# Pacing the indirect DMAs on the GpSimd queue: the pair-weight scatter and the per-edge row gather

A Trainium2 kernel in raw Bass, reviewed for correctness before it was run.

## The reference

~~~python
import numpy as np
import jax
import jax.numpy as jnp
def _softmax(x, axis=-1):
    return jax.nn.softmax(x, axis=axis)
def _gelu(x):
    return jax.nn.gelu(x, approximate=True)
def _silu(x):
    return jax.nn.silu(x)
def _sigmoid(x):
    return jax.nn.sigmoid(x)
def _layernorm(x, axis=-1, eps=1e-05):
    m = jnp.mean(x, axis=axis, keepdims=True)
    v = jnp.var(x, axis=axis, keepdims=True)
    return (x - m) / jnp.sqrt(v + eps)
def _scatter_add(tgt, idx, src, axis=0):
    return tgt.at[idx].add(src)
def _segment_sum(src, seg, n):
    return jax.ops.segment_sum(src, seg, n)
kernel_name = 'mk_gnn_ffn_d1_gnn_r8_dd4e93'
def setup_inputs(seed: int=0):
    np.random.seed(seed)
    _w = jnp.asarray
    def _rec_inputs():
        import jax
        import jax.numpy as jnp
        _gk = jax.random.key(seed)
        x = -0.0003713 + 1 * jax.random.normal(jax.random.fold_in(_gk, 1), (6250, 256), jnp.float32)
        src = jax.random.randint(jax.random.fold_in(_gk, 2), (100000,), 0, 6250, jnp.int32)
        dst = jax.random.randint(jax.random.fold_in(_gk, 3), (100000,), 0, 6250, jnp.int32)
        _o = jnp.argsort(dst, stable=True)
        src = src[_o]
        dst = dst[_o]
        edge_weight = jax.random.uniform(jax.random.fold_in(_gk, 12), (100000,), jnp.float32, 0.0, 0.999999)
        return (x, src, dst, edge_weight)
    x, src, dst, edge_weight = _rec_inputs()
    def _L0_gnn_setup():
        import jax, jax.numpy as jnp
        import numpy as np
        N = 6250
        D = 256
        E = 200000
        BN_EPS = 1e-05
        def gcn_conv(x, src, dst, w, W, b, n):
            xw = x @ W
            deg = jax.ops.segment_sum(w, dst, num_segments=n)
            dinv = jnp.where(deg > 0, jax.lax.rsqrt(deg), 0.0)
            norm = dinv[src] * w * dinv[dst]
            out = jax.ops.segment_sum(xw[src] * norm[:, None], dst, num_segments=n)
            return out + b
        key = jax.random.key(seed)
        ks = jax.random.split(key, 9)
        x = jax.random.normal(ks[0], (N, D), dtype=jnp.float32)
        edge_index = jax.random.randint(ks[1], (2, E), 0, N, dtype=jnp.int64)
        edge_weight = jax.random.uniform(ks[2], (E,), dtype=jnp.float32)
        s = 1.0 / np.sqrt(D)
        W1 = jax.random.uniform(ks[3], (D, D), minval=-s, maxval=s, dtype=jnp.float32)
        b1 = jnp.zeros((D,), dtype=jnp.float32)
        W2 = jax.random.uniform(ks[4], (D, D), minval=-s, maxval=s, dtype=jnp.float32)
        b2 = jnp.zeros((D,), dtype=jnp.float32)
        gamma = jnp.ones((D,), dtype=jnp.float32)
        beta = jnp.zeros((D,), dtype=jnp.float32)
        return {'x': x, 'edge_index': edge_index, 'edge_weight': edge_weight, 'W1': W1, 'b1': b1, 'W2': W2, 'b2': b2, 'gamma': gamma, 'beta': beta}
    _L0_gnn_all = _L0_gnn_setup()
    _L0_gnn_in = {k: v for k, v in _L0_gnn_all.items() if k in ('W1', 'b1', 'W2', 'b2', 'gamma', 'beta')}
    del _L0_gnn_all
    def _L0_ffn_setup():
        import jax, jax.numpy as jnp
        import numpy as np
        B, T, D, H, E = (16, 512, 256, 512, 8)
        key = jax.random.key(seed)
        ks = jax.random.split(key, 5)
        x = jax.random.normal(ks[0], (B, T, D), dtype=jnp.float32)
        gate_w = jax.random.normal(ks[1], (D, E), dtype=jnp.float32) * 0.02
        gate_b = jnp.zeros((E,), dtype=jnp.float32)
        W1 = jax.random.normal(ks[2], (E, D, H), dtype=jnp.float32) * 0.02
        b1 = jnp.zeros((E, H), dtype=jnp.float32)
        W2 = jax.random.normal(ks[3], (E, H, D), dtype=jnp.float32) * 0.02
        b2 = jnp.zeros((E, D), dtype=jnp.float32)
        return {'x': x, 'gate_w': gate_w, 'gate_b': gate_b, 'W1': W1, 'b1': b1, 'W2': W2, 'b2': b2}
    _L0_ffn_all = _L0_ffn_setup()
    _L0_ffn_in = {k: v for k, v in _L0_ffn_all.items() if k in ('gate_w', 'gate_b', 'W1', 'b1', 'W2', 'b2')}
    del _L0_ffn_all
    return {'x': x, 'src': src, 'dst': dst, 'edge_weight': edge_weight, 'L0_gnn_W1': _L0_gnn_in['W1'], 'L0_gnn_b1': _L0_gnn_in['b1'], 'L0_gnn_W2': _L0_gnn_in['W2'], 'L0_gnn_b2': _L0_gnn_in['b2'], 'L0_gnn_gamma': _L0_gnn_in['gamma'], 'L0_gnn_beta': _L0_gnn_in['beta'], 'L0_ffn_gate_w': _L0_ffn_in['gate_w'], 'L0_ffn_gate_b': _L0_ffn_in['gate_b'], 'L0_ffn_W1': _L0_ffn_in['W1'], 'L0_ffn_b1': _L0_ffn_in['b1'], 'L0_ffn_W2': _L0_ffn_in['W2'], 'L0_ffn_b2': _L0_ffn_in['b2']}
def reference(x, src, dst, edge_weight, L0_gnn_W1, L0_gnn_b1, L0_gnn_W2, L0_gnn_b2, L0_gnn_gamma, L0_gnn_beta, L0_ffn_gate_w, L0_ffn_gate_b, L0_ffn_W1, L0_ffn_b1, L0_ffn_W2, L0_ffn_b2):
    import jax
    import jax.numpy as jnp
    def _L0_gnn_ref(x, edge_index, edge_weight, W1, b1, W2, b2, gamma, beta):
        import jax, jax.numpy as jnp
        import numpy as np
        N = 6250
        D = 256
        E = 200000
        BN_EPS = 1e-05
        def gcn_conv(x, src, dst, w, W, b, n):
            xw = x @ W
            deg = jax.ops.segment_sum(w, dst, num_segments=n)
            dinv = jnp.where(deg > 0, jax.lax.rsqrt(deg), 0.0)
            norm = dinv[src] * w * dinv[dst]
            out = jax.ops.segment_sum(xw[src] * norm[:, None], dst, num_segments=n)
            return out + b
        n = x.shape[0]
        loop = jnp.arange(n, dtype=edge_index.dtype)
        src = jnp.concatenate([edge_index[0], loop])
        dst = jnp.concatenate([edge_index[1], loop])
        w = jnp.concatenate([edge_weight, jnp.ones((n,), dtype=edge_weight.dtype)])
        identity = x
        out = gcn_conv(x, src, dst, w, W1, b1, n)
        out = jax.nn.relu(out)
        out = gcn_conv(out, src, dst, w, W2, b2, n)
        mean = out.mean(axis=0)
        var = out.var(axis=0)
        out = (out - mean) * jax.lax.rsqrt(var + BN_EPS) * gamma + beta
        out = out + identity
        return jax.nn.relu(out)
    def _L0_ffn_ref(x, gate_w, gate_b, W1, b1, W2, b2):
        import jax, jax.numpy as jnp
        import numpy as np
        B, T, D, H, E = (16, 512, 256, 512, 8)
        Bb, Tt, Dd = x.shape
        Ee = gate_w.shape[1]
        xf = x.reshape(-1, Dd)
        N = xf.shape[0]
        logits = xf @ gate_w + gate_b
        probs = jax.nn.softmax(logits, axis=-1)
        top2_vals, top2_idx = jax.lax.top_k(probs, 2)
        cw = jnp.zeros((N, Ee), dtype=xf.dtype).at[jnp.arange(N)[:, None], top2_idx].add(top2_vals)
        def step(acc, params):
            w1, bb1, w2, bb2, we = params
            h = jax.nn.gelu(xf @ w1 + bb1, approximate=False)
            y = h @ w2 + bb2
            return (acc + we[:, None] * y, None)
        out, _ = jax.lax.scan(step, jnp.zeros_like(xf), (W1, b1, W2, b2, cw.T))
        return out.reshape(Bb, Tt, Dd)
    edge_index = jnp.stack([src, dst])
    x = x + _L0_gnn_ref(_layernorm(x, axis=-1), edge_index, edge_weight, L0_gnn_W1, L0_gnn_b1, L0_gnn_W2, L0_gnn_b2, L0_gnn_gamma, L0_gnn_beta)
    x = x + _L0_ffn_ref(_layernorm(x, axis=-1)[None], L0_ffn_gate_w, L0_ffn_gate_b, L0_ffn_W1, L0_ffn_b1, L0_ffn_W2, L0_ffn_b2)[0]
    return x
_drawn_inputs = setup_inputs
def setup_inputs(seed=0):
    import zlib
    import numpy as np
    out = dict(_drawn_inputs(seed))
    spreads = {'L0_gnn_b1': (0.0, 0.1),
     'L0_gnn_b2': (0.0, 0.8),
     'L0_gnn_gamma': (1.0, 0.2),
     'L0_gnn_beta': (0.0, 0.1),
     'L0_ffn_gate_b': (0.0, 0.739),
     'L0_ffn_b1': (0.0, 0.8),
     'L0_ffn_b2': (0.0, 0.538)}
    factors = {'L0_ffn_gate_w': 3.429, 'L0_ffn_W1': 4.916, 'L0_ffn_W2': 4.621}
    for name, (base, spread) in spreads.items():
        noise = np.random.default_rng([zlib.crc32(name.encode()), seed]).standard_normal(out[name].shape)
        drawn = base * np.exp(spread * noise) if base else spread * noise
        out[name] = jnp.asarray(drawn.astype(out[name].dtype))
    for name, factor in factors.items():
        out[name] = (out[name] * factor).astype(out[name].dtype)
    return out
~~~

## The kernel before

This version passed the check below.

Parts that the change does not touch are left out, as marked.

~~~python
from contextlib import ExitStack, contextmanager
import concourse.bass as bass
from concourse import mybir
F32 = mybir.dt.float32
I32 = mybir.dt.int32
BF16 = mybir.dt.bfloat16
ALU = mybir.AluOpType
ACT = mybir.ActivationFunctionType
AX_X = mybir.AxisListType.X
P = 128
CH = 7
GT = 14
OH = 8
WIN = 448
DG = 16
BG = 4
RW = 256
HALO = 48
MAXIN = 40
DQ = 7
KEY = 8192
ASLOTS = 7
XSLOTS = 8
XLEAD = 6
SLACK = 80
SCALED = 4
HOTS = 3
LN_EPS = 1e-05
BN_EPS = 1e-05
# ... lines 30 to 44 left out
def gnn_ffn(nc, x, src, dst, edge_weight, g_W1, g_b1, g_W2, g_b2, g_gamma, g_beta,
            gate_w, gate_b, e_W1, e_b1, e_W2, e_b2, out):
    N, D = x.shape
    E = src.shape[0]
    NX, _, H = e_W1.shape
    KC = D // P
    HC = H // P
    NT = -(-N // P)
    TAIL = N - (NT - 1) * P
    NP = NT * P
    NCH = NT // CH
    ET = -(-E // (P * 2 * GT)) * 2 * GT
    NG = ET // GT
    RB = -(-(ET + 2 * GT) // P)
    EC = RB * P
    EFULL = E // P // P
    EROWS = E // P - EFULL * P
    EREST = E - (EFULL * P + EROWS) * P
    NW = NP // WIN
    FT = (2 * N + NX * (P - 1)) // P
    assert NT == NCH * CH and NP == NW * WIN and EFULL == RB - 1 and ET % (2 * OH) == 0 and KC == 2
    NB = DG // BG
    DT = DG * GT
    DR = DT * P // RW
    BW = BG * P
    CELLS = NB * NP * BW
    UNITS = NB * NT
    PACE = GT * P * N // E
    GG = NG - DG
    assert NG % (2 * DQ) == 0 and DQ * GT * P <= 2 * GT * D + 2 * GT * P + ASLOTS * BG * P
    RH = HALO + RW + HALO
    HW = RW // 2
    assert HW == P
    assert NB * BG == DG and DR * RW == DT * P and DR <= P and UNITS % ASLOTS == 0 and GG % 2 == 0
    assert CELLS + DT * P < 2 ** 24 and MAXIN % 8 == 0 and MAXIN < HALO
    pairs = nc.dram_tensor("pair_weights", (CELLS + DT * P, 1), F32, kind="Internal").ap()
    y_tab = [nc.dram_tensor(f"conv{n}_rows", (NP, D), F32, kind="Internal").ap() for n in range(2)]
    rows_x = nc.dram_tensor("rows_for_experts", (NP + P, D + 4), F32, kind="Internal").ap()
    with ExitStack() as ctx:
        def sb(name, cols, dt=F32):
            return ctx.enter_context(nc.sbuf_tensor(name, [P, cols], dt))
        def sem(name):
            return ctx.enter_context(nc.semaphore(name))
        X = sb("X", NT * D)
        ACC = sb("ACC", KC * NP)
# ... lines 90 to 96 left out
        G = arena[:, 0:at]
        S = arena[:, at:at + 2 * GT * P]
# ... lines 99 to 112 left out
        LO = arena[:, at:at + 2 * OH * P]
        at += 2 * OH * P
        HI = arena[:, at:at + 2 * OH * NT]
# ... lines 116 to 147 left out
        DX = D + 4
        T8 = NT * NX
        XN = late(2 * CH * DX)
# ... lines 151 to 206 left out
        psum = ctx.enter_context(nc.psum_tensor("psum", [P, 8, 512], F32))
# ... lines 208 to 225 left out
        filled = [sem(f"filled{n}") for n in range(NB)]
        paired = [sem(f"paired{n}") for n in range(NB)]
        a_in = [sem(f"a_in{n}") for n in range(ASLOTS)]
        early_in = [sem(f"early_in{n}") for n in range(3)]
        dense_used, dense_added = sem("dense_used"), sem("dense_added")
        y_stored = [sem(f"y_stored{n}") for n in range(2)]
        gathered = [sem(f"gathered{n}") for n in range(GT)]
        s_ready, summed, added, agg_done = sem("s_ready"), sem("summed"), sem("added"), sem("agg_done")
        gen_staged, gen_turn, gen_gathered = sem("gen_staged"), sem("gen_turn"), sem("gen_gathered")
        sem_gen_chain, fast_chain = sem("gen_chain"), sem("fast_chain")
        gen_s, gen_summed, gen_added = sem("gen_s"), sem("gen_summed"), sem("gen_added")
        lin_done, lin_used = sem("lin_done"), sem("lin_used")
        src_ready = sem("src_ready")
        z_added = sem("z_added")
        sum_done, sq_ready, sq_used = sem("sum_done"), sem("sq_ready"), sem("sq_used")
        first_mean, shift_set, bn_set = sem("first_mean"), sem("shift_set"), sem("bn_set")
        ln_ready, lb_ready, lb_used = [sem(n) for n in ("ln_ready", "lb_ready", "lb_used")]
        ln2_set = sem("ln2_set")
        n_ready, n_turned, n_copied, logit_done = [sem(n) for n in ("n_ready", "n_turned", "n_copied", "logit_done")]
        lmax_set, exp_done = sem("lmax_set"), sem("exp_done")
        member_set, rank_done = sem("member_set"), sem("rank_done")
        xn_ready, choice_set, choice_in = sem("xn_ready"), sem("choice_set"), sem("choice_in")
        xn_stored = [sem(f"xn_stored{n}") for n in range(2)]
        total_set, iota7_set = sem("total_set"), sem("iota7_set")
        hot_ready, hot_used, slots_done = sem("hot_ready"), sem("hot_used"), sem("slots_done")
        hot_at, hot_place, hot_tile = sem("hot_at"), sem("hot_place"), sem("hot_tile")
        slots_set, row_weights, yb_ready = [
            sem(n) for n in ("slots_set", "row_weights", "yb_ready")]
        may_add = sem("may_add")
        added_out = [sem(f"added_out{n}") for n in range(4)]
        xs_in = [sem(f"xs_in{n}") for n in range(XSLOTS // 2)]
        w1_in = [sem(f"w1_in{n}") for n in range(4)]
        f_turned, f_copied, h_done, h_act, o_done, ys_ready = [sem(n) for n in ("f_turned", "f_copied", "h_done", "h_act", "o_done", "ys_ready")]
        LOADS = 9
        ROW_LOADS = 8
        BEFORE = (63, 0)
        assert BEFORE[0] % ASLOTS == 0 and NT % ASLOTS == 0 and (UNITS - BEFORE[0]) % ASLOTS == 0
        SETS = -(-NT // 4)
        PER_GROUP = ((5, 1), (16, 3))
        TURN_LAG = 3
        def region(q):
            return (q - BEFORE[0] // ASLOTS + 1) % 3
        def units_of(layer):
            n, plan = BEFORE[layer], []
            for g in range(GG):
                up, per = PER_GROUP[layer]
                m = min(BEFORE[layer] + (g + 1) * up // per, UNITS) - n if g < GG - 1 else UNITS - n
                plan.append((n, m))
                n += m
            return plan
        def finished(g):
            return NT if g == NG else max(0, min(NT, (PACE * g - SLACK) // P))
        def blocks_under(t):
            g = next(g for g in range(NG + 1) if finished(g) > t)
            under = [d for d in range(min(g, DG)) if PACE * d + SLACK + P > P * t]
            return under[-1] // BG + 1 if under else 0
        def finish_of(layer):
            plan = units_of(layer)
            ends = [next((k for k, (n, m) in enumerate(plan) if n + m >= (b + 1) * NT), GG - 1) for b in range(NB)]
            ends = [-1 if (b + 1) * NT <= BEFORE[layer] else e for b, e in enumerate(ends)]
            free = []
            for t in range(NT):
                g = next(g for g in range(NG + 1) if finished(g) > t)
                blocks = NB if layer == 0 else blocks_under(t)
                free.append(max(g - DG + 1, ends[blocks - 1] + 1 if blocks else 0, 0))
            order = sorted(range(NT), key=lambda t: (0 if layer == 0 else min(free[t], GG), t))
            groups, n = [], 0
            for k in range(GG):
                most = 1 if layer == 1 and n == 0 else 2 if k in ends else 4 - layer
                if layer == 1 and n == 1 and groups[-1]:
                    most = 0
                mine = []
                while n < NT and len(mine) < most and free[order[n]] <= k:
                    mine.append(n)
                    n += 1
                groups.append(mine)
            return order, groups, list(range(n, NT))
        FINISH = [finish_of(layer) for layer in range(2)]
        SLOT_CH = [(NCH + 1) // 2, NCH // 2]
        FFN_TURNS = (FT - 2) // XSLOTS
        Y_DVE = 4
        def sliding(row, at, n, step, width):
            a = row[:, at:at + 1]
            return bass.AP(a.tensor, a.offset, [a.ap[0], [step, n], [1, width]])
        def by_eights(eng, step):
            for j in range(XSLOTS):
                step(j, j)
            with eng.Fori(1, FFN_TURNS) as i:
                for u in range(XSLOTS):
                    step(i * XSLOTS + u, u)
            for j in range(XSLOTS * FFN_TURNS, FT):
                step(j, j % XSLOTS)
        def slot(n):
            return ring[:, n * D:(n + 1) * D]
        def turned(j):
            return bank((0, 1, 3, 4, 5, 6, 7)[j], D)
        def hot_parts(c):
            rows = slice(c * CH, (c + 1) * CH)
            at = hot_hi[c % HOTS].rearrange("p (n t) -> p n t", t=CH)
            node = hot_node[c % HOTS].rearrange("p (t k n) -> p t k n", t=CH, k=2)
            return rows, at, node
        def rows_of(table, c, tiles=CH):
            return table[bass.ds(c * (CH * P), tiles * P), :].rearrange("(t p) d -> p t d", p=P)
        def tile3(ap, n=CH):
            return ap.rearrange("p (t d) -> p t d", t=n)
        with nc.Block() as block:
            @block.sync
            def _(sp):
                for a, r in ((src, src_row), (dst, dst_row), (edge_weight, w_row)):
                    sp.dma_start(r[:, 0:EFULL * P].rearrange("p (b e) -> p b e", b=EFULL),
                                 a[0:EFULL * P * P].rearrange("(b p e) -> p b e", p=P, e=P)).then_inc(ld_edges, 16)
                sp.wait_ge(pads_set, 3)
                for a, r in ((src, src_row), (dst, dst_row), (edge_weight, w_row)):
                    e0 = EFULL * P * P
                    sp.dma_start(r[0:EROWS, EFULL * P:EC],
                                 a[e0:e0 + EROWS * P].rearrange("(p e) -> p e", e=P)).then_inc(ld_edges, 16)
                    sp.dma_start(r[EROWS:EROWS + 1, EFULL * P:EFULL * P + EREST],
                                 a[e0 + EROWS * P:E].rearrange("(p e) -> p e", p=1)).then_inc(ld_edges, 16)
                sp.wait_ge(pads_set, 8)
                for a, r in ((src, src_h), (dst, dst_h)):
                    rows = a[0:(DR + 1) * RW].rearrange("(p e) -> p e", e=RW)
                    sp.dma_start(r[0:DR, HALO:HALO + RW], rows[0:DR, :]).then_inc(ld_rows, 16)
                    sp.dma_start(r[0:DR, HALO + RW:RH], rows[1:DR + 1, 0:HALO]).then_inc(ld_rows, 16)
                    sp.dma_start(r[1:DR, 0:HALO], rows[0:DR - 1, RW - HALO:RW]).then_inc(ld_rows, 16)
                rows = edge_weight[0:DR * RW].rearrange("(p e) -> p e", e=RW)
                sp.dma_start(w_h[0:DR, HALO:HALO + RW], rows).then_inc(ld_rows, 16)
                sp.dma_start(w_h[0:DR - 1, HALO + RW:RH], rows[1:DR, 0:HALO]).then_inc(ld_rows, 16)
                def load_x():
                    for c in range(NCH):
                        if c < NCH - 1:
                            sp.dma_start(tile3(X[:, c * CH * D:(c + 1) * CH * D]), rows_of(x, c)).then_inc(ld_x[c], 16)
                        else:
                            t0 = (NT - 1) * D
                            sp.dma_start(tile3(X[:, c * CH * D:t0], CH - 1), rows_of(x, c, CH - 1)).then_inc(ld_x[c], 16)
                            sp.dma_start(X[0:TAIL, t0:t0 + D], x[(NT - 1) * P:N, :]).then_inc(ld_x[c], 16)
                for b in range(NB):
                    if b == 1:
                        load_x()
                    sp.dma_start(pairs[b * NP * BW:(b + 1) * NP * BW, :].rearrange("(p r c) o -> p r (c o)", p=P, c=D),
                                 zeros[:, :].unsqueeze(1).broadcast_to([P, NP * BW // (P * D), D])).then_inc(filled[b], 16)
                sp.dma_start(rows_x[NP:NP + P, 0:D], zeros[:, :]).then_inc(spare_zeroed, 16)
                sp.dma_start(rows_x[NP:NP + P, D:DX], zeros[:, 0:DX - D]).then_inc(spare_zeroed, 16)
                sp.wait_ge(flag_set, 1)
                general = sp.value_load(flag_i[0:1, 0:1], min_val=0, max_val=1)
                def load_early():
                    for q in range(BEFORE[0] // ASLOTS):
                        n = q * ASLOTS
                        if n % NT == 0:
                            sp.wait_ge(paired[n // NT], 16 * BG * GT)
                        if q >= 3:
                            sp.wait_ge(dense_used, (q - 2) * ASLOTS)
                        sp.dma_start(early_at[region(q)].rearrange("p (u c) -> p u c", c=BW),
                                     pairs[n * P * BW:(n + ASLOTS) * P * BW, :].rearrange("(u p c) o -> p u (c o)", p=P, c=BW)
                                     ).then_inc(early_in[region(q)], 16)
                def load_pairs(layer):
                    for n in range(BEFORE[layer], UNITS):
                        m = layer * UNITS + n
                        u = m % ASLOTS
                        if layer == 0 and n % NT == 0:
                            sp.wait_ge(paired[n // NT], 16 * BG * GT)
                        sp.wait_ge(dense_used, m - ASLOTS + 1)
                        sp.dma_start(A_in[:, u * BW:(u + 1) * BW],
# ... lines 388 to 401 left out
                    sp.wait_ge(dense_used, 2 * UNITS)
                sp.wait_ge(self_turned, 2 * NT)
                for n in range(2):
                    sp.wait_ge(y_stored[n], 32 * SLOT_CH[n])
                load_x()
                sp.dma_start(X[TAIL:P, (NT - 1) * D:NT * D], zeros[TAIL:P, :]).then_inc(ld_x[NCH - 1], 16)
                sp.wait_ge(agg_done, 2)
                for e in range(NX):
                    sp.dma_start(w2e[:, e * HC * D:(e + 1) * HC * D].rearrange("p (c d) -> p c d", c=HC),
                                 e_W2[e].rearrange("(c p) d -> p c d", p=P)).then_inc(ld_exp, 16)
                for c in range(NCH):
                    sp.wait_ge(lb_used, c + 1)
                    if c < NCH - 1:
                        sp.dma_start(rows_of(out, c), tile3(X[:, c * CH * D:(c + 1) * CH * D])).then_inc(total_set, 16)
                    else:
                        t0 = (NT - 1) * D
                        sp.dma_start(rows_of(out, c, CH - 1), tile3(X[:, c * CH * D:t0], CH - 1)).then_inc(total_set, 16)
                        sp.dma_start(out[(NT - 1) * P:N, :], X[0:TAIL, t0:t0 + D]).then_inc(total_set, 16)
                for c in range(NCH):
                    sp.wait_ge(xn_ready, CH * (c + 1))
                    sp.wait_ge(choice_in, c + 1)
                    r0 = (c % 2) * CH * DX
                    sp.dma_start(rows_of(rows_x, c), tile3(XN[:, r0:r0 + CH * DX])).then_inc(xn_stored[c % 2], 16)
                def first_weights(n):
                    e = sp.value_load(texp_i[0:1, n:n + 1], min_val=0, max_val=NX - 1)
                    if n >= 4:
                        sp.wait_ge(h_done, n - 3)
                    sp.dma_start(w1s[:, n % 4 * KC * H:(n % 4 + 1) * KC * H].rearrange("p (c h) -> p c h", c=KC),
                                 e_W1[bass.ds(e, 1), :, :].rearrange("e (c p) h -> p (e c) h", p=P)).then_inc(w1_in[n % 4], 16)
                sp.wait_ge(b1_turned, 2)
                for n in range(3):
                    first_weights(n)
                for n in range(3, FT):
                    first_weights(n)
                for u in range(4):
                    sp.wait_ge(added_out[u], 16 * len(range(u, FT, 4)))
            @block.gpsimd
            def _(pool):
                chain = Chain(pool, pool_chain)
                g = nc.gpsimd
                g.iota(iota[:, :], [[1, WIN]], base=0, channel_multiplier=0, allow_small_or_imprecise_dtypes=True)
                g.iota(offs[:, :], [[-WIN, NW]], base=0, channel_multiplier=0, allow_small_or_imprecise_dtypes=True)
                g.iota(rank8[:, :], [[-1, NX]], base=NX, channel_multiplier=0, allow_small_or_imprecise_dtypes=True)
                g.iota(place[:, :], [[0, 1]], base=0, channel_multiplier=1, allow_small_or_imprecise_dtypes=True)
                g.iota(spare[:, :], [[0, 1]], base=NP + P, channel_multiplier=1, allow_small_or_imprecise_dtypes=True)
                g.iota(tile_at[:, :], [[P, FT]], base=0, channel_multiplier=0, allow_small_or_imprecise_dtypes=True)
                g.memset(ident[:, :], 0.0)
                g.memset(before[:, :], 0.0)
                g.memset(ones[:, :], 1.0)
                g.iota(iota_b.rearrange("p (n t) -> p n t", t=GT), [[1, P], [0, GT]], base=0, channel_multiplier=0,
                       allow_small_or_imprecise_dtypes=True)
                chain(g.memset(not_pad[:, :], 0.0))
                g.affine_select(out=ident[:, :], in_=ident[:, :], compare_op=ALU.not_equal, fill=1.0, base=0,
                                pattern=[[-1, P]], channel_multiplier=1)
                g.affine_select(out=before[:, :], in_=before[:, :], compare_op=ALU.is_ge, fill=1.0, base=0,
                                pattern=[[-1, P]], channel_multiplier=1)
                g.iota(cell_at.rearrange("p (b k t) -> p b k t", b=NB, t=GT), [[NP * BW // P, NB], [1, BG], [0, GT]], base=0,
                       channel_multiplier=0, allow_small_or_imprecise_dtypes=True)
                g.iota(spare_at, [[P, DT]], base=0, channel_multiplier=1,
                       allow_small_or_imprecise_dtypes=True).then_inc(cells_at, 1)
                g.affine_select(out=not_pad[:, :], in_=not_pad[:, :], compare_op=ALU.is_gt, fill=-1.0, base=TAIL,
                                pattern=[[0, P]], channel_multiplier=-1).then_inc(consts_set, 1)
                def take_turn(sem_turn, n, at=0):
                    pool.wait_ge(sem_turn, n)
                    g.tensor_tensor(turns[:, at:at + 1], zeros[:, 0:1], zeros[:, 1:2], ALU.add).then_inc(sem_turn, 1)
                pool.sem_inc(gen_turn, 1)
                pool.wait_ge(pads_set, 5)
                pool.wait_ge(flag_set, 1)
                general = pool.value_load(flag_i[0:1, 0:1], min_val=0, max_val=1)
                with pool.If(general == 0):
                    for b in range(NB):
                        pool.wait_ge(filled[b], 16)
                        for h in range(2):
                            pool.wait_ge(cells_set, h + 1)
                            for r in range(b * BG * GT // 2, (b + 1) * BG * GT // 2):
                                t = h * DR + r
                                pool.indirect_dma_start(pairs, bass.IndirectOffsetOnAxis(cell_i[:, t:t + 1], 0),
                                                        cell_w[:, t:t + 1], None).then_inc(paired[b], 16)
                pool.wait_ge(src_ready, 1)
                pool.wait_ge(sc_set, 1)
                for layer in range(2):
                    for n in range(2):
                        pool.wait_ge(y_stored[n], 16 * SLOT_CH[n] * (layer + 1))
                    with pool.If(general == 0):
                        for k in range(GG):
                            if k >= 2:
                                pool.wait_ge(summed, GG * layer + k - 1)
                            elif layer == 0:
                                pool.wait_ge(dense_used, BEFORE[0] - (2 - k) * ASLOTS)
                            for j in range(GT):
                                n, t = k % 2 * GT + j, (DG + k) * GT + j
                                pool.indirect_dma_start(
                                    G[:, n * D:(n + 1) * D], None, y_tab[layer],
                                    bass.IndirectOffsetOnAxis(srcT[:, t:t + 1], 0)).then_inc(gathered[n // 2], 16)
                    with pool.Else():
                        with pool.Fori(0, ET) as i:
                            pool.wait_ge(gen_staged, i + (ET * layer + 1))
                            take_turn(gen_turn, i + (ET * layer + 1))
                            pool.indirect_dma_start(
                                G[:, 0:D], None, y_tab[layer],
                                bass.IndirectOffsetOnAxis(gstg[:, 0:1], 0)).then_inc(gen_gathered, 16)
                pool.wait_ge(bn_set, 1)
                for c in range(NCH):
                    for t in range(c * CH, c * CH + SCALED if c else 0):
                        rows = acc[:, :, t * P:(t + 1) * P]
                        g.tensor_tensor(rows, rows, scale_b[:, :].rearrange("p (c n) -> p c n", c=KC),
                                        ALU.mult).then_inc(lb_ready, 1)
                    for j in range(CH):
                        pool.wait_ge(ln_ready, c * CH + j + 1)
                        a = slot(c % 2 * CH + j)
                        g.tensor_tensor(a, a, bet[:, :], ALU.add).then_inc(lb_ready, 1)
                pool.wait_ge(logit_done, 1)
                g.iota(iota7.rearrange("p (n t) -> p n t", t=CH), [[1, P], [0, CH]], base=0, channel_multiplier=0,
                       allow_small_or_imprecise_dtypes=True)
                g.iota(tile_b.rearrange("p (k t) -> p k t", k=2), [[0, 2], [1, NT]], base=1, channel_multiplier=0,
                       allow_small_or_imprecise_dtypes=True).then_inc(iota7_set, 1)
                pool.wait_ge(choice_set, 1)
                for c in range(NCH):
                    if c >= 2:
                        pool.wait_ge(xn_stored[c % 2], 16 * (c // 2))
                    g.tensor_copy(tile3(XN[:, (c % 2) * CH * DX:(c % 2 + 1) * CH * DX])[:, :, D:DX],
                                  choice[:, 4 * CH * c:4 * CH * (c + 1)].rearrange("p (t k) -> p t k", k=4)
                                  ).then_inc(choice_in, 1)
                pool.wait_ge(choice_set, 2)
                chain(g.tensor_scalar(texp_f[:, :], tile_at[:, :], endx[:, 0:1], None, ALU.is_ge))
                for e in range(1, NX - 1):
                    chain(g.tensor_scalar(tile_past[:, :], tile_at[:, :], endx[:, e:e + 1], None, ALU.is_ge))
                    chain(g.tensor_tensor(texp_f[:, :], texp_f[:, :], tile_past[:, :], ALU.add))
                g.tensor_copy(texp_i[:, :], texp_f[:, :]).then_inc(b1_turned, 1)
                for c in range(2 * NCH):
                    if c % HOTS == 0:
                        continue
                    rows, at, node = hot_parts(c)
                    pool.wait_ge(hot_at, c + 1)
                    g.tensor_tensor(node[:, :, 1], at.rearrange("p n t -> p t n"),
                                    tile_b[:, rows].unsqueeze(2).broadcast_to([P, CH, FT]), ALU.mult).then_inc(hot_tile, 1)
                for n in range(2):
                    pool.wait_ge(xn_stored[n], 16 * SLOT_CH[n])
                pool.wait_ge(spare_zeroed, 32)
                pool.wait_ge(total_set, 16 * (NCH + 1))
                def gather(n):
                    u = n % XSLOTS
                    if n >= XSLOTS:
                        pool.wait_ge(f_turned, n - XSLOTS + 1)
                        pool.wait_ge(row_weights, (n - XSLOTS) * 3 + 2)
                    pool.indirect_dma_start(xs[:, u * DX:(u + 1) * DX], None, rows_x,
                                            bass.IndirectOffsetOnAxis(slot_i[:, n:n + 1], 0)).then_inc(xs_in[u // 2], 16)
                def scatter_add(n):
                    u = n % 4
                    pool.wait_ge(ys_ready, n + 1)
                    if n >= 4:
                        other = pool.value_load(gate_i[0:1, n:n + 1], min_val=0, max_val=16)
                    for earlier in range(max(0, n - 3), n):
                        pool.wait_ge(added_out[earlier % 4], 16 if earlier < 4 else other + 16 * (earlier // 4))
                    if n > 4:
                        pool.sem_inc(may_add, 1)
                    pool.indirect_dma_start(out, bass.IndirectOffsetOnAxis(slot_i[:, n:n + 1], 0),
                                            ys[:, u * D:(u + 1) * D], None, bounds_check=N - 1, oob_is_err=False,
                                            compute_op=ALU.add).then_inc(added_out[u], 16)
                pool.wait_ge(slots_set, 1)
                for n in range(XLEAD):
                    gather(n)
                pool.wait_ge(slots_set, 2)
                for n in range(FT):
                    if n + XLEAD < FT:
                        gather(n + XLEAD)
                    scatter_add(n)
# ... lines 569 to 695 left out
            def _(dve):
# ... lines 697 to 753 left out
                SPAN = HALO + HW
# ... lines 755 to 922 left out
                def finish_rest(layer, first, chain):
                    for i in range(first, NT):
                        if layer == 1 and i == 1:
                            set_shift(chain)
                        finish(layer, i)
# ... lines 928 to 932 left out
                def aggregate(layer):
# ... lines 934 to 942 left out
                    with dve.If(general == 0):
# ... lines 944 to 950 left out
                        def add_block(b):
                            for k in range(BG):
                                n = DG * layer + b * BG + k
                                at = base_of(b * BG + k)
                                if k == 0:
                                    dve.wait_ge(dense_used, UNITS * layer + (b + 1) * NT)
                                dve.wait_ge(added, GG * layer + so_far[0])
                                dve.wait_ge(dense_added, n)
                                a = acc[:, :, bass.ds(at, P)]
                                v.tensor_tensor(a, a, psum[:, 6:8, k * P:(k + 1) * P], ALU.add).then_inc(dense_added, 1)
                            so_far[1] += BG
                        def add_group(k):
                            at = base_of(DG + k)
                            dve.wait_ge(summed, GG * layer + k + 1)
                            dve.wait_ge(added, GG * layer + k)
                            dve.wait_ge(dense_added, DG * layer + so_far[1])
                            a = acc[:, :, bass.ds(at, P)]
# ... lines 968 to 972 left out
                        for k, (first_unit, units) in enumerate(units_of(layer)):
                            while blocks < NB and (blocks + 1) * NT <= first_unit:
                                add_block(blocks)
                                blocks += 1
                            if k + 1 < GG:
                                build(k + 1)
                            while blocks < NB and (blocks + 1) * NT <= first_unit + units:
                                add_block(blocks)
                                blocks += 1
                            if layer == 1 and k and 0 in FINISH[1][1][k - 1]:
                                set_shift(chain_fast)
                            for i in FINISH[layer][1][k]:
                                finish(layer, i)
                            add_group(k)
                        dve.wait_ge(added, GG * (layer + 1))
                        v.memset(dscr[:, :], 0.0).then_inc(agg_done, 1)
                        finish_rest(layer, NT - len(FINISH[layer][2]), chain_fast)
# ... lines 990 to 1175 left out
            def _(pe):
# ... lines 1177 to 1240 left out
                def linear(layer, i):
                    t, n, W = FINISH[layer][0][i], NT * layer + i, (W1g, W2g)[layer]
                    if n >= 2:
                        pe.wait_ge(lin_used, n - 1)
                    if layer == 1 and i == 1:
                        pe.wait_ge(shift_set, 1)
                    for k in range(KC):
                        ins = m.matmul(bank(4 + n % 2, D), acc[:, k, t * P:(t + 1) * P], W[:, k * D:(k + 1) * D],
                                       start=(k == 0), stop=(k == KC - 1))
                    ins.then_inc(lin_done, 1)
                    if layer == 0 and i >= TURN_LAG:
                        turn_self(1, i - TURN_LAG, FINISH[0][0][i - TURN_LAG], 6)
                def mean_of_first():
# ... lines 1254 to 1257 left out
                def linear_rest(layer, first):
                    for i in range(first, NT):
                        if layer == 1 and i == 1:
                            mean_of_first()
                        linear(layer, i)
# ... lines 1263 to 1265 left out
                def aggregate(layer):
                    pe.wait_ge(sc_set, 1)
                    def turn_set(n):
                        if n >= 3:
                            pe.wait_ge(self_added, 4 * (n - 2))
                        for t in range(4 * n, min(4 * n + 4, NT)):
                            c, j = divmod(t, CH)
                            pe.wait_ge(y0_dve, Y_DVE * c + min(j + 1, Y_DVE))
                            pe.wait_ge(y0_act, (CH - Y_DVE) * c + max(j + 1 - Y_DVE, 0))
# ... lines 1275 to 1278 left out
                    with pe.If(general == 0):
                        def unit(n, table):
                            b, t = divmod(n, NT)
                            if t == 0 and b + NB * layer:
                                pe.wait_ge(dense_added, BG * (NB * layer + b))
                            for c in range(KC):
                                ins = m.matmul(bank(6 + c, BW), X[:, t * D + c * P:t * D + (c + 1) * P], table,
# ... lines 1286 to 1292 left out
                        if layer == 0:
# ... lines 1294 to 1296 left out
                            for q in range(batches):
                                pe.wait_ge(early_in[region(q)], q // 3 * 16 + 16)
                                for u in range(ASLOTS):
# ... lines 1300 to 1302 left out
                                    elif u == ASLOTS - 1:
                                        ins.then_inc(dense_used, ASLOTS)
                                    if u % 3 == 2 and sets < SETS:
                                        turn_set(sets)
                                        sets += 1
                        pe.wait_ge(self_added, NT * (layer + 1))
                        for k, (first_unit, units) in enumerate(units_of(layer)):
                            if GG * layer + k >= 2:
                                pe.wait_ge(added, GG * layer + k - 1)
                            for j in range(GT):
                                n = k % 2 * GT + j
                                pe.wait_ge(s_ready, GG * GT * layer + k * GT + j + 1)
                                if j % 2 == 0:
                                    pe.wait_ge(gathered[n // 2], 32 * (GG // 2 * layer + k // 2 + 1))
                                for c in range(KC):
                                    ins = m.matmul(bank(2 * (k % 2) + c, P), G[:, n * D + c * P:n * D + (c + 1) * P],
# ... lines 1319 to 1321 left out
                                for d in range(units * j // GT, units * (j + 1) // GT):
                                    dense(first_unit + d)
                                if layer == 1 and k and j == 2 and 0 in FINISH[1][1][k - 1]:
                                    mean_of_first()
                                if j % 3 == 2 and j // 3 < len(FINISH[layer][1][k]):
                                    i = FINISH[layer][1][k][j // 3]
                                    blocks = NB if layer == 0 else blocks_under(FINISH[1][0][i])
                                    if DG * layer + blocks:
                                        pe.wait_ge(dense_added, DG * layer + BG * blocks)
                                    linear(layer, i)
                        pe.wait_ge(added, GG * (layer + 1))
                        pe.wait_ge(dense_added, DG * (layer + 1))
                        linear_rest(layer, NT - len(FINISH[layer][2]))
# ... lines 1335 to 1389 left out
                for c in range(2 * NCH):
# ... lines 1391 to 1395 left out
                    for j in range(CH):
                        ins = m.matmul(bank(5, 2 * FT), lo[:, :, j], hot_node[c % HOTS][:, j * 2 * FT:(j + 1) * 2 * FT], start=(c + j == 0),
                                       stop=(c == 2 * NCH - 1 and j == CH - 1))
                    ins.then_inc(hot_used, 1)
                m.matmul(bank(3, 8), ident[:, :], zeros[:, 0:8], start=True, stop=True).then_inc(slots_done, 1)
# ... lines 1401 to 1442 left out
_INS = ['x', 'src', 'dst', 'edge_weight', 'L0_gnn_W1', 'L0_gnn_b1', 'L0_gnn_W2', 'L0_gnn_b2', 'L0_gnn_gamma',
        'L0_gnn_beta', 'L0_ffn_gate_w', 'L0_ffn_gate_b', 'L0_ffn_W1', 'L0_ffn_b1', 'L0_ffn_W2', 'L0_ffn_b2']
_OUTS = [((6250, 256), 'float32')]
def kernel(**inputs):
# ... lines 1447 to 1452 left out
    for name in _INS:
        a = _np.ascontiguousarray(inputs[name])
        arrays[f"in_{name}_dram"] = a
        args.append(nc.dram_tensor(f"in_{name}_dram", a.shape, _mybir.dt.from_np(a.dtype), kind="ExternalInput").ap())
    for i, (shape, dtype) in enumerate(_OUTS):
        dt = _mybir.dt.from_np(_np.dtype(dtype))
        args.append(nc.dram_tensor(f"out_{i}_dram", shape, dt, kind="ExternalOutput").ap())
# ... lines 1460 to 1463 left out
~~~

## The change

The GpSimd queue issues long runs of indirect DMAs: 56 scatters per block into `pairs`, and 14 row gathers per group into `G`. The change limits how far the queue runs ahead of completed transfers, with `AHEAD = 4`. Within a block of scatters or a layer of gathers, before every second transfer from the fifth on, the queue is meant to wait until the transfers four places back are complete, so that at most four are outstanding. It reuses the completion semaphores `paired` and `gathered`, so no new semaphore or buffer is needed.

~~~diff
--- before.py
+++ after.py
@@ -303,8 +303,9 @@
         FINISH = [finish_of(layer) for layer in range(2)]
         SLOT_CH = [(NCH + 1) // 2, NCH // 2]
         FFN_TURNS = (FT - 2) // XSLOTS
         Y_DVE = 4
+        AHEAD = 4
         def sliding(row, at, n, step, width):
             a = row[:, at:at + 1]
             return bass.AP(a.tensor, a.offset, [a.ap[0], [step, n], [1, width]])
         def by_eights(eng, step):
@@ -473,9 +474,11 @@
                         pool.wait_ge(filled[b], 16)
                         for h in range(2):
                             pool.wait_ge(cells_set, h + 1)
                             for r in range(b * BG * GT // 2, (b + 1) * BG * GT // 2):
-                                t = h * DR + r
+                                t, before_it = h * DR + r, h * BG * GT // 2 + r - b * BG * GT // 2
+                                if before_it >= AHEAD and r % 2 == 0:
+                                    pool.wait_ge(paired[b], 16 * (before_it - AHEAD + 2))
                                 pool.indirect_dma_start(pairs, bass.IndirectOffsetOnAxis(cell_i[:, t:t + 1], 0),
                                                         cell_w[:, t:t + 1], None).then_inc(paired[b], 16)
                 pool.wait_ge(src_ready, 1)
                 pool.wait_ge(sc_set, 1)
@@ -489,8 +492,12 @@
                             elif layer == 0:
                                 pool.wait_ge(dense_used, BEFORE[0] - (2 - k) * ASLOTS)
                             for j in range(GT):
                                 n, t = k % 2 * GT + j, (DG + k) * GT + j
+                                if j % 2 == 0 and k * GT + j >= AHEAD:
+                                    back_k, back_j = divmod(k * GT + j - AHEAD, GT)
+                                    pool.wait_ge(gathered[(back_k % 2 * GT + back_j) // 2],
+                                                 32 * (GG // 2 * layer + back_k // 2 + 1))
                                 pool.indirect_dma_start(
                                     G[:, n * D:(n + 1) * D], None, y_tab[layer],
                                     bass.IndirectOffsetOnAxis(srcT[:, t:t + 1], 0)).then_inc(gathered[n // 2], 16)
                     with pool.Else():
~~~

## The check

The check is the build for the chip, then a run in the instruction-level simulator with its race detector on. The run must end, and the outputs must be finite and agree with the reference within bounds. The ways it can end:

A. it passes
B. a data race: two accesses to the same memory (SBUF, PSUM or DRAM) that nothing orders, a PSUM bank conflict among them
C. a semaphore race: a wait that different increments can meet, or an increment or clear that is not ordered with a wait and can change what the wait sees
D. deadlock or hang: instructions wait on each other for ever, whether the build finds the cycle, the simulator stops, or the run times out
E. NaN or inf turns up in an output or on the way
F. wrong values: finite, but they differ from the reference by more than the check allows
G. a read of memory that was never written or still holds another tile's data, or an access out of bounds
H. the build refuses the kernel: no space, an operand or instruction that the hardware rules do not allow, or a check of the builder such as low-precision accumulation
I. the chip stops the program with an error

## The review, before the run

**Sizes.** E = 100000 gives ET = 784, NG = 56 and GG = 40. NT = 49, NCH = 7, NB = 4, BG = 4 and GT = 14. The scatter has `BG * GT // 2` = 28 transfers per half and 56 per block. The gather has 40 groups of 14 in each layer.

**Gather waits.** `j`, `k * GT` and `AHEAD` are all even, so `back_j` is even and names the first gather of a semaphore pair.
- The index `(back_k % 2 * GT + back_j) // 2` is the one that the two gathers incremented through `gathered[n // 2]`.
- Each semaphore gets 32 per group of its parity, which is 20 groups per layer. Before the wait, exactly `32 * (20 * layer + back_k // 2 + 1)` has been issued on it, and the wait asks for all of that.
- Within a layer, the next increment comes from group `back_k + 2`, later on the same queue and behind the `summed` wait; from layer 0 to layer 1 it comes behind the `y_stored` waits. Only one set of increments can meet this wait.
- At k = 1, j = 0 the wait reaches back to k = 0, j = 10, which is semaphore 5 at 32. In layer 1, k = 0, j = 4 it waits on semaphore 0 for 32 * 21 = 672, and 20 * 32 + 32 has been issued.
- PE waits on the same totals as before. Safe.

**Scatter waits.** All 56 transfers of a block increment one semaphore, `paired[b]`. The new line is `pool.wait_ge(paired[b], 16 * (before_it - AHEAD + 2))`.
- At b = 0, h = 0, r = 4, four scatters are issued and may add 64 in total. The wait asks for 32.
- At r = 6, six are issued and the wait asks for 64 of 96.
- At the start of h = 1, `before_it` is 28 and the wait asks for 416 of 448. At the last one it asks for 832 of 864.
- Every such wait asks for two transfers' worth less than has been issued, so the last four transfers can all be unfinished when it begins.

The value 32 therefore does not mean that scatters 0 and 1 are complete. The Trainium skill's page "DMA: Bandwidth & Descriptors" says that a software-generated DMA gets one increment from each of 16 engines, which finish independently. It warns that when transfers in flight share a semaphore, early completions of a later one can fill the count for an earlier one. Here scatters 2 and 3 can supply part of the 32. Sharing the GpSimd queue does not order the completions, and nothing else separates them.

The rest of the kernel avoids this form. `sp.wait_ge(paired[n // NT], 16 * BG * GT)` waits for the whole block. `a_in`, `early_in`, `w1_in`, `added_out` and `xn_stored` have one semaphore per slot or parity. The `gathered` waits ask for both members of a pair. The scatter throttle is the only visible wait on part of what is in flight.

No data depends on the early wait, since the final 16 * 56 still guards the readers. Values would thus stay right even if it passed early. A race detector that judges the wait itself can still object.

**Deadlock.** Both new waits need only transfers already issued on this queue. `cells_set` is waited on before the half begins, and DVE does not need these scatters to make the second half's cells. No cycle appears.

**Data and bounds.** Cell indices, weights, destinations and `G` slots are unchanged. `t` is still `h * DR + r`, and DR = 112 matches DT = 224. No operand shape changes.

**Numerics and build.** No arithmetic changes. About 100 scatter waits and 550 gather waits are added, all with static values. No new SBUF, PSUM or semaphore is used.

**Least trusted place:** the partial wait on `paired[b]`, first reached at r = 4 of block 0. It passes only if the detector takes completions on one software queue as ordered.

A 20%, B 2%, C 73%, D 2%, E 0.5%, F 1%, G 0.5%, H 0.5%, I 0.5%

Forecast: C

## The result

The version failed with a semaphore race.

~~~text
SemaphoreRace: Pool (I-2504) waits for semaphore $149 paired0 >= 32, which can be met by Pool (I-2492) (incremented it to 16), Pool (I-2495) (incremented it to 32) and also by Pool (I-2498) (incremented it to 48), Pool (I-2501) (incremented it to 64): on hardware the wait may pass after either.
~~~

## The repair

A later version passed the same check. Against the failing version:

~~~diff
--- before.py
+++ after.py
@@ -469,21 +469,19 @@
                 pool.wait_ge(pads_set, 5)
                 pool.wait_ge(flag_set, 1)
                 general = pool.value_load(flag_i[0:1, 0:1], min_val=0, max_val=1)
                 with pool.If(general == 0):
                     for b in range(NB):
                         pool.wait_ge(filled[b], 16)
                         for h in range(2):
                             pool.wait_ge(cells_set, h + 1)
                             for r in range(b * BG * GT // 2, (b + 1) * BG * GT // 2):
-                                t, before_it = h * DR + r, h * BG * GT // 2 + r - b * BG * GT // 2
-                                if before_it >= AHEAD and r % 2 == 0:
-                                    pool.wait_ge(paired[b], 16 * (before_it - AHEAD + 2))
+                                t = h * DR + r
                                 pool.indirect_dma_start(pairs, bass.IndirectOffsetOnAxis(cell_i[:, t:t + 1], 0),
                                                         cell_w[:, t:t + 1], None).then_inc(paired[b], 16)
                 pool.wait_ge(src_ready, 1)
                 pool.wait_ge(sc_set, 1)
                 for layer in range(2):
                     for n in range(2):
                         pool.wait_ge(y_stored[n], 16 * SLOT_CH[n] * (layer + 1))
                     with pool.If(general == 0):
                         for k in range(GG):
~~~

## Why

**The fault.** All 56 scatters of a block complete into one semaphore, through `.then_inc(paired[b], 16)`. The added line waits on that semaphore for part of what is in flight:

`pool.wait_ge(paired[b], 16 * (before_it - AHEAD + 2))`

**The arithmetic.** The first such wait comes where `before_it` is 4, in block 0, `h = 0`, `r = 4`. By then the queue has issued the scatters for r = 0, 1, 2 and 3, which together add 64. The wait asks for 16 * (4 - 4 + 2) = 32.

The tool's message has the same numbers. Four increments, counted to 16, 32, 48 and 64, belong to the four scatters issued before the wait. I-2492 and I-2495 are those for r = 0 and 1, and I-2498 and I-2501 are those for r = 2 and 3. I-2504 is the instruction that waits for `paired0 >= 32`.

In issue order, the first two scatters bring the count to 32. Nothing makes all of their increments arrive in that order, because no wait stands between any of the four and the engines finish independently. The third or fourth can supply part of the count. The wait can then pass with scatter 0 or 1 unfinished, and so does not establish what its value suggests.

The Trainium skill's page "DMA: Bandwidth & Descriptors" gives the cause on hardware. A DMA runs on up to 16 engines that finish independently, so a later DMA in flight on the same semaphore can fill the count of an earlier one.

Every later scatter wait has the same form: it asks for 32 less than has been issued. The check reported the first one.

**The repair.** It deletes `before_it`, its `if` line and the wait, and restores `t = h * DR + r`. With the partial wait gone, every wait on `paired` in the lines shown is for the whole block, `16 * BG * GT` = 896, which only all 56 increments together can reach. That removes the race at its cause; it does not hide it. The cost is that the scatters are no longer paced.

**What the repair leaves.** `AHEAD = 4` and the waits on `gathered` stay, and that version passes. Those waits differ in form. Each asks for everything issued so far on its semaphore: both gathers of a pair, and all earlier groups and layers. The next increments come two groups later on the same queue, so only one set of increments can meet the wait. The gather pacing has nothing to do with the failure.

**A repair that keeps the pacing (not run).** The scatters could be spread over several semaphores, as the gathers are. Each pacing wait would ask for the full amount issued on its semaphore, and the readers of `pairs` would wait on all of them.

**Not settled.** No run shows whether pacing the scatters would have gained anything. The version before the change passed without it.

## On a chip

The early pass itself can happen on a chip, because the Trainium skill's "DMA: Bandwidth & Descriptors" says that a DMA can fill the count of an earlier one in flight on the same semaphore. By the code shown it would only loosen the pacing: the readers of `pairs` still wait for all 56 scatters of a block, and the version before the change passed with no order among the scatters. No chip run is shown.

## The review in hindsight

The review forecast C and named the wait, the trip and the value that the tool then reported.

The deciding step was to compare, wait by wait, what had been issued on the semaphore with what the wait asked for: "four scatters are issued and may add 64 in total. The wait asks for 32." It then refused to take the shared queue as an order of completions.

Doing the same sum for the gathers separated the two halves of the change. There each wait asks for all that has been issued on its semaphore. The repair bears this out, since it keeps the gather waits and passes.

The review also judged that data would stay right because the final 16 * 56 guards the readers, and still did not count that as a pass. The 20% left for A rested on whether the checker orders completions on one software queue; the result shows that here it does not.

## What to carry to other kernels

When a change paces DMAs by waiting on a completion semaphore, compare the wait's value with all that has been issued on that semaphore by then. If it asks for less, and no wait for the earlier transfers stands before the later ones are issued, the later transfers can help to meet it, even when all were issued from one queue. Give each slot or pair in flight its own semaphore and wait for its full total, with no further increment issued until that wait has passed. A wait that guards no data can still fail the check.
